# A change to a kernel

A Trainium2 kernel in raw Bass. Each change is traced through the code before it is run; then its result is given, and at the end why.

## The inputs

The reference program's inputs, by name, type and shape:

~~~text
L0_attn_a_x: float32 [8, 256, 128]
L0_attn_a_in_proj_w: float32 [512, 128]
L0_attn_a_in_proj_b: float32 [512]
L0_attn_a_conv_w: float32 [256, 1, 4]
L0_attn_a_conv_b: float32 [256]
L0_attn_a_x_proj_w: float32 [40, 256]
L0_attn_a_dt_proj_w: float32 [256, 8]
L0_attn_a_dt_proj_b: float32 [256]
L0_attn_a_A_log: float32 [256, 16]
L0_attn_a_D_param: float32 [256]
L0_attn_a_out_proj_w: float32 [128, 256]
L0_attn_a_out_proj_b: float32 [128]
L0_attn_b_W: float32 [384, 128]
L0_attn_b_b: float32 [384]
L0_ffn_w_qr: float32 [4, 128]
L0_ffn_w_kvr: float32 [4, 128]
L0_ffn_w_q: float32 [4, 512, 128]
L0_ffn_w_kv: float32 [4, 1024, 128]
L0_ffn_w_out: float32 [4, 128, 512]
L0_ffn_null_kv: float32 [2, 4, 8, 1, 64]
L0_ffn_null_token: float32 [1, 1, 128]
L1_attn_a_W_qk: float32 [128, 128]
L1_attn_a_W_v: float32 [128, 128]
L1_attn_a_alibi_slope: float32 [1]
L1_attn_b_w_attn: float32 [384, 128]
L1_attn_b_w_proj: float32 [128, 128]
L1_ffn_W_r: float32 [128, 128]
L1_ffn_W_k: float32 [128, 128]
L1_ffn_W_v: float32 [128, 128]
L1_ffn_mu_r: float32 [128]
L1_ffn_mu_k: float32 [128]
L2_attn_a_Wq: float32 [128, 128]
L2_attn_a_bq: float32 [128]
L2_attn_a_Wk: float32 [128, 128]
L2_attn_a_bk: float32 [128]
L2_attn_a_Wv: float32 [128, 128]
L2_attn_a_bv: float32 [128]
L2_attn_a_Wo: float32 [128, 128]
L2_attn_a_bo: float32 [128]
L2_attn_a_R: float32 [8, 8]
L2_attn_b_Wq: float32 [128, 128]
L2_attn_b_bq: float32 [128]
L2_attn_b_Wk: float32 [128, 128]
L2_attn_b_bk: float32 [128]
L2_ffn_router_w: float32 [128, 8]
L2_ffn_router_b: float32 [8]
L2_ffn_w1: float32 [8, 128, 512]
L2_ffn_b1: float32 [8, 512]
L2_ffn_w2: float32 [8, 512, 128]
L2_ffn_b2: float32 [8, 128]
L2_ffn_ow1: float32 [128, 512]
L2_ffn_ob1: float32 [512]
L2_ffn_ow2: float32 [512, 128]
L2_ffn_ob2: float32 [128]
L3_attn_a_Wq: float32 [1024, 128]
L3_attn_a_bq: float32 [1024]
L3_attn_a_Wk: float32 [1024, 128]
L3_attn_a_bk: float32 [1024]
L3_attn_a_Wv: float32 [1024, 128]
L3_attn_a_bv: float32 [1024]
L3_attn_a_Wo: float32 [128, 1024]
L3_attn_a_bo: float32 [128]
L3_attn_b_Wq: float32 [128, 128]
L3_attn_b_Wk: float32 [128, 128]
L3_attn_b_Wv: float32 [128, 128]
L3_attn_b_Wo: float32 [128, 128]
L3_ffn_in_proj_w: float32 [4, 384, 128]
L3_ffn_in_proj_b: float32 [4, 384]
L3_ffn_out_proj_w: float32 [4, 128, 128]
L3_ffn_out_proj_b: float32 [4, 128]
L3_ffn_ln1_w: float32 [4, 128]
L3_ffn_ln1_b: float32 [4, 128]
L3_ffn_lin1_w: float32 [4, 512, 128]
L3_ffn_lin1_b: float32 [4, 512]
L3_ffn_lin2_w: float32 [4, 128, 512]
L3_ffn_lin2_b: float32 [4, 128]
L3_ffn_ln2_w: float32 [4, 128]
L3_ffn_ln2_b: float32 [4, 128]
L3_ffn_gate_w: float32 [4, 128]
L3_ffn_gate_b: float32 [4]
~~~

## The kernel

This version passes the check below. Parts that the changes do not touch are left out, as marked.

~~~python
from contextlib import ExitStack
import concourse.bass as bass
import numpy as np
from concourse import mybir
F32 = mybir.dt.float32
BF16 = mybir.dt.bfloat16
ALU = mybir.AluOpType
ACT = mybir.ActivationFunctionType
AX_X = mybir.AxisListType.X
P = 128
B, T, D = 8, 256, 128
TT = T // P
# ... lines 13 to 26 left out
    def sem(self, name):
        s = self.nc.alloc_semaphore(f"{self.name}_{name}")
        self.sems.append(s)
        return s
# ... lines 31 to 37 left out
class Steps:
    def __init__(self, eng, sem):
        self.eng, self.sem, self.n = eng, sem, 0
# ... lines 41 to 43 left out
    def wait(self):
        self.eng.wait_ge(self.sem, self.n)
# ... lines 46 to 48 left out
    def restart(self):
        self.wait()
        self.eng.sem_clear(self.sem)
        self.n = 0
def layer_norm_stage(nc, g, name, big=None, have=0):
    first = TT * have
    groups = [range(t, min(t + 4, NT)) for t in range(first, NT, 4)]
    with Stage(nc, name) as st:
# ... lines 57 to 64 left out
        with nc.Block() as block:
# ... lines 66 to 75 left out
            def _(dve):
                for c in range(len(groups) + 1):
                    if c < len(groups):
                        for t in groups[c]:
                            dve.bn_stats(stats[:, t, :], g.x[:, t, :]).then_inc(stats_done, 1)
                        for t in groups[c]:
                            dve.wait_ge(stats_done, t - first + 1)
# ... lines 83 to 89 left out
            def _(pool):
# ... lines 91 to 93 left out
                for c, group in enumerate(groups):
                    tiles = slice(group[0], group[-1] + 1)
                    pool.wait_ge(aggr_done, group[-1] - first + 1)
# ... lines 97 to 101 left out
            def _(pe):
                for t in range(NT):
                    if t >= first:
                        pe.wait_ge(h_done, t - first + 1)
# ... lines 106 to 128 left out
class SlotPlan:
    H, HD, HP, NC = 16, 8, 4, 4
    KEYS = {None: ((0, 256), (0, 256)), "causal": ((0, 128), (0, 256)), "window": ((0, 128), (64, 256))}
    MASKED = {"causal": ((0, 128), (128, 256)), "window": ((0, 128), (64, 256))}
    QUERIES = {None: ((0, 256), (0, 256)), "causal": ((0, 256), (128, 256)), "window": ((0, 192), (128, 256))}
    def __init__(self, units, early, late, extra, mask=None, first=(), maxima=True):
        self.units, self.U, self.mask = units, units * self.NC, mask
        self.lag = 1 if mask is None else 2
        self.steps = range(-1, self.U + extra)
        self.tables = early, late
# ... lines 139 to 145 stand in the diff
            if maxima and u + 1 < self.U:
                order.append(("m", u + 1))
            order += self.late(u)
        self.number = {item: n for n, item in enumerate(order)}
    def items(self, u, table):
        unit, c = divmod(u, self.NC)
        return [(what, unit + rel) for what, rel in table.get(c, ()) if 0 <= unit + rel < self.units
                and (rel <= 0 or unit >= 0)]
    def early(self, u):
        return self.items(u, self.tables[0])
    def late(self, u):
        return self.items(u, self.tables[1])
    def at(self, kt):
        return slice(kt * self.n[0], kt * self.n[0] + self.n[kt])
    def pair(self, first, p):
        n = 2 * ((first + p) % 3)
        return slice(n, n + 2)
    def scores_at(self, u, p):
        return self.pair(4 * u - 2, p)
    def turned_at(self, u, p):
        return self.pair(4 * u + 4, p)
    def turns(self, u, c):
        r = u // self.NC + 2
        return r if 0 <= u < self.U and u % self.NC == c and r < self.units else None
    def behind(self, u, c, rel):
        r = u // self.NC - rel
        return r if u % self.NC == c and 0 <= r < self.units else None
    def ends(self, j):
        return j // self.NC if 0 <= j < self.U and j % self.NC == self.NC - 1 else None
class SlotSems:
    def __init__(self, st):
        self.zeroed = st.sem("zeroed")
        self.v_zeroed = st.sem("v_zeroed")
        self.qk_first = [st.sem(f"qk_first{c}") for c in range(4)]
        self.cut = st.sem("cut")
        self.x_mm = st.sem("x_mm")
        self.x_used = st.sem("x_used")
        self.stored = st.sem("stored")
        self.qk_in = st.sem("qk_in")
        self.scored = st.sem("scored")
# ... lines 186 to 195 left out
class BatchNorms:
    def __init__(self, st, first=0, name="ln"):
        self.first = first
# ... lines 199 to 207 left out
    def moments_dve(self, dve, g, r):
        n = r - self.first
        if n >= 2:
            dve.wait_ge(self.h_ready, n - 1)
        for t in range(TT):
            dve.bn_stats(self.stats[:, n % 2, t, :], g.x[:, TT * r + t, :]).then_inc(self.stats_done, 1)
        for t in range(TT):
            dve.wait_ge(self.stats_done, TT * n + t + 1)
            ins = dve.bn_aggr(self.mv[:, n % 2, t, :], self.stats[:, n % 2, t, :])
        ins.then_inc(self.var_ready, 1)
    def power_pool(self, pool, g, r):
        n = r - self.first
# ... lines 220 to 225 left out
    def apply_dve(self, dve, g, r):
        n = r - self.first
        dve.wait_ge(self.rstd_ready, n + 1)
        for t in range(TT):
            ins = dve.tensor_scalar(g.h[:, TT * r + t, :], g.x[:, TT * r + t, :], self.mv[:, n % 2, t, 0:1],
                                    self.rstd[:, n % 2, t:t + 1], ALU.subtract, ALU.mult)
        ins.then_inc(self.h_ready, 1)
    def rest_dve(self, dve, g):
        for r in range(self.first, min(self.first + 2, B)):
            self.moments_dve(dve, g, r)
        for r in range(self.first, B):
            self.apply_dve(dve, g, r)
            if r + 2 < B:
                self.moments_dve(dve, g, r + 2)
    def turn_pe(self, pe, g, r, to):
        if r >= self.first:
            pe.wait_ge(self.h_ready, r - self.first + 1)
# ... lines 243 to 247 left out
        self.qk = st.sb("qk", [P, 2, 2, a.NC, T])
# ... lines 249 to 261 left out
def slot_setup_pool(pool, a, b):
    pool.memset(b.negm[:], 0.0).then_inc(b.sems.zeroed, 1)
    pool.memset(b.qk[:, 1, 0, :, :], 0.0).then_inc(b.sems.zeroed, 1)
def slot_setup_act(act, g, a, b):
    for n in range(2):
        act.activation(b.qk[:, n, 1, :, :].rearrange("p c (t k) -> p (c t) k", t=TT),
                       g.ones[:].unsqueeze(1).to_broadcast([P, a.NC * TT, P]), ACT.Copy, scale=g.w("slot_one"))\
           .then_inc(b.sems.zeroed, 1)
def slot_setup_q_dve(dve, a, b):
    dve.memset(b.qk[:, 0, 0, :, :], 0.0).then_inc(b.sems.zeroed, 1)
def slot_setup_v_dve(dve, a, b):
    s = b.sems
    dve.memset(b.v[:], 0.0).then_inc(s.v_zeroed, 1)
    dve.wait_ge(s.v_zeroed, 1)
    dve.memset(b.v[:, :, :, :, a.HD:a.HD + 1], 1.0).then_inc(s.zeroed, 1)
def slot_wait_qk(eng, s, r, c):
    if r == 0:
        eng.wait_ge(s.qk_first[c], 64)
    elif c == 0:
        eng.wait_ge(s.qk_in, 64 * r)
def slot_store_sp(sp, a, b, scratch, r):
    s = b.sems
    sp.wait_ge(s.x_used, a.number[("qk", r)] + 1)
    if r == 0:
        sp.wait_ge(s.zeroed, 6)
        for c in range(a.NC):
            for h in range(a.HP):
                rows = 32 * c + a.HD * h
                sp.dma_start(b.qk[32 * h:32 * h + a.HD, 0, :, c, :], b.pk[rows:rows + a.HD, 0, :, :])\
                  .then_inc(s.qk_first[c], 16)
        return
    if r >= 3:
        slot_wait_qk(sp, s, r - 2, 0)
    sp.dma_start(scratch[r % 2], b.pk[:, r % 2, :, :].rearrange("p n t -> p (n t)")).then_inc(s.stored, 16)
    sp.wait_ge(s.stored, 16 * r)
    if r >= 2:
        sp.wait_ge(s.st_mm, 2 * a.NC * (r - 1))
    of = scratch[r % 2].rearrange("(c h e) (n t) -> h e n c t", c=a.NC, h=a.HP, n=2)
    for h in range(a.HP):
        sp.dma_start(b.qk[32 * h:32 * h + a.HD, r % 2, :, :, :], of[h]).then_inc(s.qk_in, 16)
def slot_x_pe(pe, a, b, item):
    n = a.number[item]
    if n:
        pe.wait_ge(b.sems.x_used, n)
def slot_front_pe(pe, a, b, h, item, wq, wk, wv):
# ... lines 307 to 313 left out
    last.then_inc(b.sems.x_mm, 1)
def slot_front_act(act, a, b, item, bq, bk, scale):
    s = b.sems
    what, r = item
    act.wait_ge(s.x_mm, a.number[item] + 1)
    if what == "qk":
        if r == 2:
            for c in range(a.NC):
                slot_wait_qk(act, s, 0, c)
        elif r >= 3:
            act.wait_ge(s.stored, 16 * (r - 2))
        act.activation(b.pk[:, r % 2, 0, :], b.X[:, 0:T], ACT.Identity, bias=bq, scale=scale)
        act.activation(b.pk[:, r % 2, 1, :], b.X[:, T:2 * T], ACT.Identity, bias=bk).then_inc(s.x_used, 1)
    else:
        if r == 0:
            act.wait_ge(s.zeroed, 6)
        act.activation(b.v[:, r % 2, :, :, 0:a.HD], b.X[:, 0:T].rearrange("p (t h e) -> p t h e", t=TT, h=a.H),
                       ACT.Copy).then_inc(s.x_used, 1)
def slot_scores_pe(pe, g, a, b, u):
    s = b.sems
    r, c = divmod(u, a.NC)
    slot_wait_qk(pe, s, r, c)
# ... lines 336 to 340 left out
    for t in range(TT):
        lo, hi = a.keys[t]
        for h in range(a.HP):
            rows = slice(32 * h, 32 * (h + 1))
            last = pe.matmul(S[h][:, t * T:t * T + hi - lo], b.qk[rows, r % 2, 0, c, t * P:(t + 1) * P],
                             b.qk[rows, r % 2, 1, c, lo:hi], start=(t == 0), stop=(a.mask is None and t == TT - 1),
                             skip_group_check=True, tile_position=(32 * h, 0))
            if a.mask is None and t == TT - 1 and h % 2:
                last.then_inc(s.scored, 1)
    if a.mask is not None:
        for h in range(a.HP):
            for t in range(TT):
                lo, hi = a.masked[t]
                at = t * T + lo - a.keys[t][0]
                last = pe.matmul(S[h][:, at:at + hi - lo], g.ident_bf[:], g.masks[a.mask][:, t, lo:hi],
                                 start=False, stop=(t == TT - 1), skip_group_check=True)
            if h % 2:
                last.then_inc(s.scored, 1)
def slot_turned_scores_pe(pe, a, b, u):
    s = b.sems
    r, c = divmod(u, a.NC)
    pe.wait_ge(s.x_used, a.number[("m", u)] + 1)
# ... lines 363 to 375 left out
def slot_pv_pe(pe, a, b, j):
    s = b.sems
    r, c = divmod(j, a.NC)
    if c == 0:
        pe.wait_ge(s.x_used, a.number[("v", r)] + 1)
    pe.wait_ge(s.expd if a.mask is None else s.masked, 2 * (j + 1))
# ... lines 382 to 390 left out
def slot_turn_max_pe(pe, g, a, b, u):
# ... lines 392 to 396 left out
    last.then_inc(s.x_mm, 1)
# ... lines 398 to 403 left out
def slot_turn_o_pe(pe, g, a, b, item):
# ... lines 405 to 409 left out
    last.then_inc(b.sems.x_mm, 1)
def slot_project_pe(pe, a, b, item, wo):
# ... lines 412 to 414 left out
    last.then_inc(b.sems.x_mm, 1)
# ... lines 416 to 423 left out
def slot_cut_pool(pool, a, b, u):
    s = b.sems
    for p in range(2):
# ... lines 427 to 430 left out
        if a.mask == "window":
# ... lines 432 to 438 left out
def slot_max_dve(dve, a, b, u, p):
    s = b.sems
    dve.wait_ge(s.scored, 2 * u + p + 1)
    S = b.R[:, a.scores_at(u, p), :]
    at = slice(64 * p + a.HD, 64 * p + a.HD + 33, 32)
    if a.mask is None:
# ... lines 445 to 452 left out
def slot_add_max_dve(dve, a, b, u):
    s = b.sems
    r, c = divmod(u, a.NC)
    dve.wait_ge(s.x_mm, a.number[("m", u)] + 1)
    dve.tensor_tensor(b.qA[:, u % 2, :], b.qk[:, r % 2, 0, c, :], b.X[:, 0:T], ALU.add).then_inc(s.x_used, 1)
def slot_norm_dve(dve, a, b, j):
# ... lines 459 to 462 left out
    dve.reciprocal(b.rden[:, j % 2, :, :], tk[:, :, :, a.HD]).then_inc(s.recip, 1)
    dve.wait_ge(s.recip, j + 1)
    dve.tensor_tensor(b.o[:, r % 2, :, 32 * c:32 * (c + 1)].rearrange("p t (h e) -> p t h e", h=a.HP),
                      tk[:, :, :, 0:a.HD],
                      b.rden[:, j % 2, :, :].unsqueeze(3).to_broadcast([P, TT, a.HP, a.HD]), ALU.mult)\
       .then_inc(s.o_norm, 1)
def slot_attention_stage(nc, g, name, W, scale, mask=None, project=False, have=0, leave=0):
# ... lines 470 to 476 stand in the diff
    with Stage(nc, name) as st:
        b = SlotBuffers(st, a)
        s = b.sems
        ln = BatchNorms(st, have)
        nx = BatchNorms(st, 0, "next")
        bqs = st.sb("bqs", [P, 1])
# ... lines 483 to 487 left out
        with nc.Block() as block:
# ... lines 489 to 493 left out
            def _(pool):
                for r in range(have, 2):
                    ln.power_pool(pool, g, r)
                slot_setup_pool(pool, a, b)
                for u in range(U + 2):
                    if u < U and mask is not None:
                        slot_cut_pool(pool, a, b, u)
                    if (r := a.turns(u, 1)) is not None and r >= have:
                        ln.power_pool(pool, g, r)
# ... lines 503 to 509 left out
                    if (r := a.behind(u, *POWER)) is not None and r < leave:
                        nx.power_pool(pool, g, r)
            @block.tensor
            def _(pe):
                def other(item):
                    if item[0] == "h":
                        slot_x_pe(pe, a, b, item)
                        ln.turn_pe(pe, g, item[1], b.X).then_inc(s.x_mm, 1)
                    elif item[0] in ("qk", "v"):
                        slot_front_pe(pe, a, b, hT[item[1]], item, wq, wk, wv)
                    elif item[0] == "t":
# ... lines 521 to 523 left out
                for item in a.first:
                    other(item)
                pe.wait_ge(s.zeroed, 6)
                for u in a.steps:
# ... lines 528 to 531 left out
                    for item in a.early(u):
# ... lines 533 to 539 left out
                    for item in a.late(u):
                        other(item)
            @block.scalar
            def _(act):
                def other(item):
                    if item[0] == "t":
                        act.wait_ge(s.x_mm, a.number[item] + 1)
                        act.activation(b.oT[:], b.X[:, 0:T], ACT.Copy).then_inc(s.x_used, 1)
                    elif item[0] == "h":
                        act.wait_ge(s.x_mm, a.number[item] + 1)
                        act.activation(hT[item[1]], b.X[:, 0:T], ACT.Copy).then_inc(s.x_used, 1)
                    elif item[0] != "y":
# ... lines 552 to 557 left out
                for item in a.first:
                    other(item)
                for u in a.steps:
                    if 0 <= u - a.lag < U:
                        slot_out_act(act, a, b, u - a.lag)
                    for item in a.early(u):
                        other(item)
                    if 0 <= u < U:
                        slot_exp_act(act, a, b, u, 0)
                        slot_exp_act(act, a, b, u, 1)
                    for item in a.late(u):
# ... lines 569 to 580 stand in the diff
                            slot_max_dve(dve, a, b, u + 1, p)
                    for item in a.early(u):
                        if item[0] == "y":
                            r = item[1]
                            dve.wait_ge(s.x_mm, a.number[item] + 1)
                            xb = g.x[:, TT * r:TT * r + TT, :]
                            dve.tensor_tensor(xb, xb, b.X[:, 0:T].rearrange("p (t d) -> p t d", t=TT), ALU.add)\
                               .then_inc(s.x_used, 1)
# ... lines 589 to 591 left out
                    if 0 <= j < U:
                        r, c = divmod(j, NC)
                        if c == 0 and r >= 2:
                            if project:
                                dve.wait_ge(s.x_mm, a.number[("t", r - 2)] + 1)
# ... lines 597 to 599 left out
                    if (r := a.turns(u, 1)) is not None and r >= have:
                        ln.moments_dve(dve, g, r)
                    if (r := a.turns(u, 2)) is not None and r >= have:
                        ln.apply_dve(dve, g, r)
                    if (r := a.behind(u, *MOMENTS)) is not None and r < leave:
                        if project:
                            dve.wait_ge(s.x_used, a.number[("y", r)] + 1)
                        else:
                            dve.wait_ge(x_done, r + 1)
                        nx.moments_dve(dve, g, r)
                    if (r := a.behind(u, *APPLY)) is not None and r < leave:
                        nx.apply_dve(dve, g, r)
class LinearSems:
    def __init__(self, st):
        names = ("zeroed", "v_zeroed", "x_mm", "x_used", "bent", "phi", "stored", "qk_in", "scored", "low_masked",
                 "high_copied", "high_masked", "pv", "oc_cp", "turned", "den", "recip", "o_norm")
        (self.zeroed, self.v_zeroed, self.x_mm, self.x_used, self.bent, self.phi, self.stored, self.qk_in, self.scored,
         self.low_masked, self.high_copied, self.high_masked, self.pv, self.oc_cp, self.turned, self.den, self.recip,
         self.o_norm) = [st.sem(n) for n in names]
        self.qk_first = [st.sem(f"qk_first{c}") for c in range(4)]
class LinearBuffers:
    def __init__(self, st, a):
        self.qk = st.sb("qk", [P, 2, 2, a.NC, T])
        self.pk = st.sb("pk", [P, 2, 2 * T])
        self.ex = st.sb("ex", [P, 2 * T])
        self.v = st.sb("v", [P, 2, TT, a.H, 32])
        self.sT = st.sb("sT", [P, a.lag + 1, a.HP, TT * a.n[0]])
        self.oc = st.sb("oc", [P, 2, T])
        self.rden = st.sb("rden", [P, 2, TT, a.HP])
        self.o = st.sb("o", [P, 2, TT, D])
        self.oT = st.sb("oT", [P, T])
        self.S = st.ps("S", [P, a.HP, 512])
        self.X = st.ps("X", [P, 512])
        self.O = st.ps("O", [P, 512])
        self.TK = st.ps("TK", [P, 512])
# ... lines 635 to 642 stand in the diff
        b = LinearBuffers(st, a)
        s = b.sems
        ln = BatchNorms(st, have)
        nx = BatchNorms(st, 0, "next")
        wq, wk, wv, wo = (g.w("L1b_" + n) for n in ("wq", "wk", "wv", "wo"))
        hT = [g.hT[:, r * T:(r + 1) * T] for r in range(B)]
        def diagonal(t, p):
            return t[:, 2 * p:2 * p + 2, :].rearrange("p h (k q) -> p (h k) q", k=TT)[:, :, 0:P]
        with nc.Block() as block:
            @block.sync
            def _(sp):
                for r in range(B):
                    sp.wait_ge(s.phi, r + 1)
                    if r == 0:
                        sp.wait_ge(s.zeroed, 3)
                        for c in range(NC):
                            for h in range(HP):
                                rows = 32 * c + a.HD * h
                                sp.dma_start(b.qk[32 * h:32 * h + a.HD, 0, :, c, :],
                                             b.pk[rows:rows + a.HD, 0, :].rearrange("p (n t) -> p n t", n=2))\
                                  .then_inc(s.qk_first[c], 16)
                        continue
                    if r >= 3:
                        slot_wait_qk(sp, s, r - 2, 0)
                    sp.dma_start(scratch[r % 2], b.pk[:, r % 2, :]).then_inc(s.stored, 16)
                    sp.wait_ge(s.stored, 16 * r)
                    if r >= 2:
                        sp.wait_ge(s.scored, 2 * NC * (r - 1))
                    of = scratch[r % 2].rearrange("(c h e) (n t) -> h e n c t", c=NC, h=HP, n=2)
                    for h in range(HP):
                        sp.dma_start(b.qk[32 * h:32 * h + a.HD, r % 2, :, :, :], of[h]).then_inc(s.qk_in, 16)
            @block.gpsimd
            def _(pool):
# ... lines 676 to 689 stand in the diff
            @block.tensor
            def _(pe):
                def other(item):
                    if item[0] == "h":
                        slot_x_pe(pe, a, b, item)
                        ln.turn_pe(pe, g, item[1], b.X).then_inc(s.x_mm, 1)
                    elif item[0] in ("qk", "v"):
                        slot_front_pe(pe, a, b, hT[item[1]], item, wq, wk, wv)
                    elif item[0] == "t":
                        slot_turn_o_pe(pe, g, a, b, item)
                    else:
                        slot_project_pe(pe, a, b, item, wo)
                def scores(u):
                    r, c = divmod(u, NC)
                    slot_wait_qk(pe, s, r, c)
                    if u >= 1:
                        pe.wait_ge(s.low_masked, u)
                        pe.wait_ge(s.high_copied, u)
                    for kt in range(TT):
                        lo, hi = a.queries[kt]
                        for h in range(HP):
                            rows = slice(32 * h, 32 * (h + 1))
                            last = pe.matmul(b.S[:, h, a.at(kt)],
                                             b.qk[rows, r % 2, 1, c, kt * P:(kt + 1) * P], b.qk[rows, r % 2, 0, c, lo:hi],
                                             start=True, stop=True, skip_group_check=True, tile_position=(32 * h, 0))
                            if kt == TT - 1 and h % 2:
                                last.then_inc(s.scored, 1)
                def values(j):
                    r, c = divmod(j, NC)
                    if c == 0:
                        pe.wait_ge(s.x_used, a.number[("v", r)] + 1)
                    pe.wait_ge(s.low_masked, j + 1)
# ... lines 722 to 738 left out
                for item in a.first:
                    other(item)
                for u in a.steps:
# ... lines 742 to 744 left out
                    for item in a.early(u):
# ... lines 746 to 750 left out
                    for item in a.late(u):
                        other(item)
            @block.scalar
            def _(act):
                def other(item):
                    what, r = item
                    if what == "y":
                        return
                    act.wait_ge(s.x_mm, a.number[item] + 1)
                    if what == "qk":
                        if r:
                            act.wait_ge(s.phi, r)
                        if r == 2:
                            for c in range(NC):
                                slot_wait_qk(act, s, 0, c)
                        elif r >= 3:
                            act.wait_ge(s.stored, 16 * (r - 2))
                        act.activation(b.ex[:], b.X[:], ACT.Exp).then_inc(s.bent, 1)
                        act.activation(b.pk[:, r % 2, :], b.X[:], ACT.Relu).then_inc(s.x_used, 1)
                    elif what == "v":
                        if r == 0:
                            act.wait_ge(s.zeroed, 3)
                        act.activation(b.v[:, r % 2, :, :, 0:a.HD],
                                       b.X[:, 0:T].rearrange("p (t h e) -> p t h e", t=TT, h=a.H), ACT.Copy)\
                           .then_inc(s.x_used, 1)
                    else:
                        to = b.oT[:] if what == "t" else hT[r]
                        act.activation(to, b.X[:, 0:T], ACT.Copy).then_inc(s.x_used, 1)
                for item in a.first:
                    other(item)
                for u in a.steps:
# ... lines 782 to 785 left out
                    for item in a.early(u):
                        other(item)
                    if 0 <= u < U:
                        act.wait_ge(s.scored, 2 * u + 2)
                        act.activation(b.sT[:, u % (a.lag + 1), 2:4, 0:a.width], b.S[:, 2:4, 0:a.width],
                                       ACT.Copy).then_inc(s.high_copied, 1)
                    for item in a.late(u):
                        other(item)
            @block.vector
            def _(dve):
                def phi(r):
                    dve.wait_ge(s.bent, r + 1)
                    dve.wait_ge(s.x_used, a.number[("qk", r)] + 1)
                    dve.scalar_tensor_tensor(out=b.pk[:, r % 2, :], in0=b.ex[:], scalar=1.0, in1=b.pk[:, r % 2, :],
                                             op0=ALU.min, op1=ALU.add).then_inc(s.phi, 1)
                def mask_low(u):
                    dve.wait_ge(s.scored, 2 * u + 1)
# ... lines 803 to 807 left out
                    ins.then_inc(s.low_masked, 1)
                def norm(j):
# ... lines 810 to 812 left out
                    dve.tensor_scalar(b.rden[:, j % 2, :, :], tk[:, :, :, a.HD], 1e-6, None, ALU.add).then_inc(s.den, 1)
                    dve.wait_ge(s.den, j + 1)
                    dve.reciprocal(b.rden[:, j % 2, :, :], b.rden[:, j % 2, :, :]).then_inc(s.recip, 1)
                    dve.wait_ge(s.recip, j + 1)
                    if c == 0 and r >= 2:
                        dve.wait_ge(s.x_mm, a.number[("t", r - 2)] + 1)
                    dve.tensor_tensor(b.o[:, r % 2, :, 32 * c:32 * (c + 1)].rearrange("p t (h e) -> p t h e", h=HP),
# ... lines 820 to 832 stand in the diff
                            dve.wait_ge(s.x_mm, a.number[("y", r)] + 1)
                            xb = g.x[:, TT * r:TT * r + TT, :]
                            dve.tensor_tensor(xb, xb, b.X[:, 0:T].rearrange("p (t d) -> p t d", t=TT), ALU.add)\
                               .then_inc(s.x_used, 1)
                    if 0 <= u < U:
                        mask_low(u)
                    if 0 <= u - a.lag < U:
                        norm(u - a.lag)
# ... lines 841 to 850 stand in the diff
                    if (r := a.behind(u, 2, 2)) is not None and r < leave:
                        nx.apply_dve(dve, g, r)
def encoder_stage(nc, g, name, have=0, leave=0):
    E, UNITS, NF = 4, 2 * B, 4
    early = {0: [("qk", 1)], 1: [("f1", -2)], 2: [("y", -1)], 3: [("f3", -2)]}
    late = {0: [("t1", -2)], 1: [("t", -1)], 2: [("f2", -2)], 3: [("v", 1)]}
    a = SlotPlan(UNITS, early, late, 14)
    U, NC = a.U, a.NC
    scale = a.HD ** -0.5
    scratch = nc.dram_tensor(f"{name}_scratch", (2, P, 2 * T), F32).ap()
    with Stage(nc, name) as st:
# ... lines 862 to 872 left out
        ln = BatchNorms(st, have)
# ... lines 874 to 914 left out
        with nc.Block() as block:
            @block.sync
            def _(sp):
# ... lines 918 to 931 left out
                for r in range(UNITS):
# ... lines 933 to 937 left out
                    if r + 2 < UNITS:
                        sp.wait_ge(s.x_mm, max(a.number[("v", r)], a.number[("qk", r)]) + 1)
                        sp.wait_ge(s.x_used, a.number[("qk", r)] + 1)
                        load(r + 2, "a")
            @block.gpsimd
            def _(pool):
                for r in range(have, min(have + 2, B)):
                    ln.power_pool(pool, g, r)
                slot_setup_pool(pool, a, b)
                for r in range(have + 2, B):
                    ln.power_pool(pool, g, r)
# ... lines 949 to 987 left out
            def _(pe):
                def other(item):
# ... lines 990 to 995 left out
                    elif what == "t":
                        slot_turn_o_pe(pe, g, a, b, item)
                    elif what == "y":
                        pe.wait_ge(b_in[r % 3], 16 * (r // 3 + 1))
                        slot_project_pe(pe, a, b, item, part(r, "wo"))
                    else:
# ... lines 1002 to 1017 left out
                        last.then_inc(s.x_mm, 1)
                for r in range(B):
                    if r >= 4:
                        pe.wait_ge(summed, r - 3)
                    ln.turn_pe(pe, g, r, b.R[:, r % 4, 0:T]).then_inc(turned, 1)
# ... lines 1023 to 1033 left out
                pe.wait_ge(s.zeroed, 6)
# ... lines 1035 to 1050 left out
            def _(act):
                def other(item):
# ... lines 1053 to 1060 left out
                    elif what in ("t", "t1", "f1", "f2"):
                        act.wait_ge(s.x_mm, a.number[item] + 1)
                        if what == "t":
                            act.wait_ge(b_in[r % 3], 16 * (r // 3 + 1))
                            act.activation(b.oT[:], b.X[:, 0:T], ACT.Identity, bias=part(r, "bv")).then_inc(s.x_used, 1)
                        elif what == "t1":
                            act.activation(x1T[:], b.X[:, 0:T], ACT.Copy).then_inc(s.x_used, 1)
                        else:
# ... lines 1069 to 1072 left out
                            ins.then_inc(s.x_used, 1)
# ... lines 1074 to 1093 left out
            def _(dve):
# ... lines 1095 to 1098 left out
                def pick(k):
                    of = masked if k else lg
# ... lines 1101 to 1131 left out
                def moments(n, of, stated):
                    for t in range(TT):
                        dve.bn_stats(stats[:, n, t, :], of[:, t, :]).then_inc(stats_done, 1)
# ... lines 1135 to 1139 left out
                for u in a.steps:
# ... lines 1141 to 1143 left out
                    for item in a.early(u):
                        what, r = item
                        if what == "y":
                            dve.wait_ge(hob_ready, r + 1)
                            dve.wait_ge(s.x_mm, a.number[item] + 1)
# ... lines 1149 to 1151 left out
                            dve.sem_inc(s.x_used, 1)
                        elif what == "f3":
# ... lines 1154 to 1156 left out
                            dve.wait_ge(s.x_mm, a.number[item] + 1)
# ... lines 1158 to 1160 left out
                            dve.sem_inc(s.x_used, 1)
# ... lines 1162 to 1165 left out
                    if (r := at_step(u, 3, -1)) is not None:
                        dve.wait_ge(rstd_ready, powers)
                        if r:
                            dve.wait_ge(x1b_ready, r)
                            dve.wait_ge(s.x_mm, a.number[("t1", r - 1)] + 1)
# ... lines 1171 to 1198 left out
def wide_attention_stage(nc, g, name, leave=0):
    H, HD = 16, 64
    NC = H * HD // P
    U = B * NC
# ... lines 1203 to 1211 left out
    with Stage(nc, name) as st:
# ... lines 1213 to 1226 left out
        (bias, bo_added, x_mm, x_used, scored, maxed, expd, recip, normed, turned, prT_cp, pv, oT_cp) = [
            st.sem(n) for n in ("bias", "bo_added", "x_mm", "x_used", "scored", "maxed", "expd", "recip", "normed",
# ... lines 1229 to 1232 left out
        with nc.Block() as block:
# ... lines 1234 to 1245 left out
            def _(pe):
                def use_bank(item):
                    n = number[item]
                    if n:
                        pe.wait_ge(x_used, n)
                for u in steps:
                    if 0 <= u < U:
                        pe.wait_ge(x_used, number[("qk", u)] + 1)
# ... lines 1254 to 1261 left out
                        last.then_inc(scored, 1)
                    w = u + FRONT
                    if w < U:
# ... lines 1265 to 1269 left out
                        last.then_inc(x_mm, 1)
# ... lines 1271 to 1281 left out
                    if w < U:
# ... lines 1283 to 1287 left out
                        last.then_inc(x_mm, 1)
                    j = u - PV
                    if 0 <= j < U:
                        pe.wait_ge(x_used, number[("v", j)] + 1)
# ... lines 1292 to 1300 left out
                    for item in projected(u):
# ... lines 1302 to 1310 left out
                        last.then_inc(x_mm, 1)
            @block.scalar
            def _(act):
                act.activation(bqs[:], bq, ACT.Copy, scale=scale).then_inc(bias, 1)
                for u in steps:
# ... lines 1316 to 1325 left out
                    if w < U:
                        act.wait_ge(x_mm, number[("v", w)] + 1)
                        act.activation(v[:, w % 6, :, :], X[:, 0:T].rearrange("p (t n) -> p t n", t=TT), ACT.Copy)\
                           .then_inc(x_used, 1)
# ... lines 1330 to 1337 left out
            def _(dve):
                dve.wait_ge(bias, 1)
                for u in steps:
# ... lines 1341 to 1344 left out
                    if 0 <= u < U:
                        dve.wait_ge(scored, u + 1)
# ... lines 1347 to 1349 left out
                    if w < U:
                        c = w % NC
                        dve.wait_ge(x_mm, number[("qk", w)] + 1)
                        dve.tensor_scalar(qT[:, w % 2, :], X[:, 0:T], scale, bqs[:, c:c + 1], ALU.mult, ALU.add)
                        dve.tensor_scalar(kT[:, w % 2, :], X[:, T:2 * T], bk[:, c:c + 1], None, ALU.add)\
                           .then_inc(x_used, 1)
# ... lines 1356 to 1359 left out
                    for item in projected(u):
# ... lines 1361 to 1363 left out
                        dve.wait_ge(x_mm, number[item] + 1)
                        xb = g.x[:, TT * b:TT * b + TT, :]
                        dve.tensor_tensor(xb, xb, X[:, 0:T].rearrange("p (t d) -> p t d", t=TT), ALU.add)\
                           .then_inc(x_used, 1)
# ... lines 1368 to 1450 left out
def kernel_attention_stage(nc, g, name):
    C = 512
    H, HD = 16, 8
    inv = HD ** -0.5
    with Stage(nc, name) as st:
        qk = st.sb("qk", [P, 2, NTOK])
# ... lines 1457 to 1614 left out
def moe_stage(nc, g, name, big=None, have=0):
# ... lines 1616 to 1623 left out
    with Stage(nc, name) as st:
# ... lines 1625 to 1642 left out
        with Stage(nc, name + "r") as sr:
            ln = BatchNorms(sr, have)
# ... lines 1645 to 1725 left out
        with Stage(nc, name + "e") as se:
            H = se.ps("H", [P, 2, C])
# ... lines 1728 to 2032 left out
def mamba_stage(nc, g, name):
# ... lines 2034 to 2036 left out
    N = STATE
    ROWS = 80
    ax, az = g.w("m_in_w"), g.w("m_in_b")
    with Stage(nc, name) as st:
# ... lines 2041 to 2176 left out
        with Stage(nc, name + "s") as ss:
# ... lines 2178 to 2198 left out
            with nc.Block() as block:
                @block.tensor
                def _(pe):
# ... lines 2202 to 2219 left out
                    for q in range(Q + 2):
# ... lines 2221 to 2231 left out
                        if j >= 0:
                            first, last_ = j % N == 0, j % N == N - 1
# ... lines 2234 to 2372 left out
def routed_attention_stage(nc, g, name, big=None, have=0, leave=0):
    plan = RoutedPlan()
    U, NB, G, H, DH, NQ, NK = plan.UNITS, plan.NB, plan.G, 8, 64, 128, 64
    ROWS = B * 2 * G
    wq, wk, wv, wo = g.big("r_wq"), g.big("r_wk"), g.big("r_wv"), g.big("r_wo")
    with Stage(nc, name) as st:
# ... lines 2379 to 2383 left out
        with Stage(nc, name + "r") as sr:
            ln = BatchNorms(sr, have)
# ... lines 2386 to 2390 left out
            mask = sr.sb("mask", [ROWS, T])
# ... lines 2392 to 2793 left out
        self.masks = {m: sb(f"mask_{m}", [P, TT, T], BF16) for m in ("causal", "window")}
# ... lines 2795 to 2802 left out
def load_stage(nc, g):
    with Stage(nc, "load") as st:
        x_in, zero, made, w_in = st.sem("x_in"), st.sem("zero"), st.sem("made"), st.sem("w_in")
        with nc.Block() as block:
            @block.sync
            def _(sp):
                sp.dma_start(g.x[:], g.a["x"].rearrange("b (t p) d -> p (b t) d", p=P)).then_inc(x_in, 16)
                n, first = g.W.shape[1], g.first_columns
# ... lines 2811 to 2857 left out
LAYERS = ["L0_attn_a", "L0_ffn", "L0_attn_b", "L0_ffn", "L1_attn_a", "L1_ffn", "L1_attn_b", "L1_ffn",
          "L2_attn_a", "L2_ffn", "L2_attn_b", "L2_ffn", "L3_attn_a", "L3_ffn", "L3_attn_b", "L3_ffn"]
OWN_NORM = ("L1_attn_b", "L0_ffn", "L2_ffn", "L0_attn_b", "L2_attn_b", "L3_attn_b", "L3_ffn")
LEFT = {"L0_ffn": 6, "L0_attn_b": 7, "L1_attn_b": 7, "L2_attn_b": 7, "L3_attn_a": 7, "L3_ffn": 7, "L3_attn_b": 7}
def build_program(nc, weights, a, layers=range(16)):
    with ExitStack() as stack:
# ... lines 2864 to 2868 left out
        for n in layers:
# ... lines 2870 to 2877 left out
            have = LEFT.get(LAYERS[n - 1], 0) if n and n - 1 in layers else 0
# ... lines 2879 to 3054 left out
    for to, of in (("ob", "out_proj_b"), ("b2", "lin2_b"), ("n1w", "ln1_w"), ("n1b", "ln1_b"),
                   ("n2w", "ln2_w"), ("n2b", "ln2_b")):
# ... lines 3057 to 3072 left out
~~~

## The check

Each version is built for the chip and then run in the instruction-level simulator with its race detector on. The run must end, and the outputs must be finite and agree with the reference within bounds. A version can fail by a data race, a semaphore race, a deadlock, NaN or inf, wrong values, a read of memory that it has not written, or a refusal by the build. The simulator fills memory that was never written with NaN and refuses most reads of bytes that still belong to an earlier tile.

## Change 1, to the kernel above

~~~diff
--- before.py
+++ after.py
@@ -139,7 +139,7 @@
         self.keys, self.queries, self.masked = self.KEYS[mask], self.QUERIES[mask], self.MASKED.get(mask)
         self.n = [hi - lo for lo, hi in self.queries]
         self.width = sum(self.n)
-        self.first = list(first) + [("qk", 0), ("v", 0)]
+        self.first = list(first) if first else [("qk", 0), ("v", 0)]
         order = self.first[:]
         for u in self.steps:
             order += self.early(u)
@@ -470,7 +470,7 @@
     early, late = {0: [("qk", 1)], 1: [("v", 1)]}, {3: [("h", 2)]}
     if project:
         early[3], late[2] = [("y", -1)], [("t", -1)]
-    a = SlotPlan(B, early, late, 4, mask, [("h", 0), ("h", 1)])
+    a = SlotPlan(B, early, late, 4, mask, [("h", 0), ("qk", 0), ("v", 0), ("h", 1)])
     U, NC = a.U, a.NC
     MOMENTS, POWER, APPLY = ((0, 2), (0, 2), (2, 2)) if project else ((2, 1), (3, 1), (0, 2))
     scratch = nc.dram_tensor(f"{name}_scratch", (2, P, 2 * T), F32).ap()
@@ -569,12 +569,15 @@
                         other(item)
             @block.vector
             def _(dve):
-                for r in range(have, 2):
-                    ln.moments_dve(dve, g, r)
+                if have < 1:
+                    ln.moments_dve(dve, g, 0)
                 slot_setup_q_dve(dve, a, b)
-                for r in range(have, 2):
-                    ln.apply_dve(dve, g, r)
+                if have < 1:
+                    ln.apply_dve(dve, g, 0)
                 slot_setup_v_dve(dve, a, b)
+                if have < 2:
+                    ln.moments_dve(dve, g, 1)
+                    ln.apply_dve(dve, g, 1)
                 for u in a.steps:
                     if u + 1 < U:
                         for p in range(2):
@@ -635,8 +638,8 @@
         self.sems = LinearSems(st)
 def linear_attention_stage(nc, g, name, have=0, leave=0):
     early = {2: [("t", -1)], 3: [("y", -1)]}
-    late = {0: [("qk", 1)], 1: [("v", 1)], 3: [("h", 2)]}
-    a = SlotPlan(B, early, late, 5, "causal", [("h", 0), ("h", 1)], maxima=False)
+    late = {0: [("v", 1)], 1: [("h", 2)], 2: [("qk", 2)]}
+    a = SlotPlan(B, early, late, 5, "causal", [("h", 0), ("qk", 0), ("v", 0), ("h", 1), ("qk", 1)], maxima=False)
     U, NC, HP = a.U, a.NC, a.HP
     scratch = nc.dram_tensor(f"{name}_scratch", (2, P, 2 * T), F32).ap()
     with Stage(nc, name) as st:
@@ -676,14 +679,14 @@
                 for r in range(have, 2):
                     ln.power_pool(pool, g, r)
                 pool.memset(b.qk[:, 1, :, :, :], 0.0).then_inc(s.zeroed, 1)
-                for u in range(U + 1):
-                    if u < U:
+                for u in range(-1, U + 1):
+                    if 0 <= u < U:
                         pool.wait_ge(s.high_copied, u + 1)
                         m = diagonal(b.sT[:, u % (a.lag + 1), :, :], 1)
                         pool.affine_select(out=m, in_=m, compare_op=ALU.is_ge, fill=0.0, base=0,
                                            pattern=[[0, 2 * TT], [1, P]], channel_multiplier=-1)\
                             .then_inc(s.high_masked, 1)
-                    if (r := a.turns(u, 1)) is not None and r >= have:
+                    if (r := a.behind(u, 3, -3)) is not None and r >= have:
                         ln.power_pool(pool, g, r)
                     if (r := a.behind(u, 0, 2)) is not None and r < leave:
                         nx.power_pool(pool, g, r)
@@ -820,13 +823,18 @@
                                       tk[:, :, :, 0:a.HD],
                                       b.rden[:, j % 2, :, :].unsqueeze(3).to_broadcast([P, TT, HP, a.HD]), ALU.mult)\
                        .then_inc(s.o_norm, 1)
-                for r in range(have, 2):
-                    ln.moments_dve(dve, g, r)
+                if have < 1:
+                    ln.moments_dve(dve, g, 0)
                 dve.memset(b.qk[:, 0, :, :, :], 0.0).then_inc(s.zeroed, 1)
-                for r in range(have, 2):
-                    ln.apply_dve(dve, g, r)
+                if have < 1:
+                    ln.apply_dve(dve, g, 0)
                 slot_setup_v_dve(dve, a, b)
+                if have < 2:
+                    ln.moments_dve(dve, g, 1)
                 phi(0)
+                if have < 2:
+                    ln.apply_dve(dve, g, 1)
+                phi(1)
                 for u in a.steps:
                     for what, r in a.early(u):
                         if what == "y":
@@ -841,10 +849,10 @@
                     for what, r in a.late(u):
                         if what == "qk":
                             phi(r)
-                    if (r := a.turns(u, 1)) is not None and r >= have:
+                    if (r := a.behind(u, 0, -2)) is not None and r >= max(have, 2):
+                        ln.apply_dve(dve, g, r)
+                    if (r := a.behind(u, 3, -3)) is not None and r >= have:
                         ln.moments_dve(dve, g, r)
-                    if (r := a.turns(u, 2)) is not None and r >= have:
-                        ln.apply_dve(dve, g, r)
                     if (r := a.behind(u, 0, 2)) is not None and r < leave:
                         dve.wait_ge(s.x_used, a.number[("y", r)] + 1)
                         nx.moments_dve(dve, g, r)
~~~

### Trace

1. The hunks, in the diff's order.
 - `SlotPlan.first`: a passed list is now used whole; an empty one falls back to `qk 0, v 0`.
 - `slot_attention_stage` plan: order `h0, qk0, v0, h1`, all through bank `b.X` with `x_mm`/`x_used`.
 - Its vector setup: moments and apply of unit 1 move behind `slot_setup_v_dve`; `zeroed`, `var_ready`, `h_ready`.
 - `linear_attention_stage` plan: `v` goes to late 0, `h 2` to late 1, `qk 2` to late 2; `qk1` joins `first`. Touches `b.qk`, `b.pk`, `b.ex`, `b.v`, `phi`, `stored`, `qk_in`.
 - Its pool loop starts at -1; power goes to `behind(u, 3, -3)`.
 - Its vector setup: unit 1 is split around `phi(0)`, and `phi(1)` is added.
 - Its vector loop: apply at `behind(u, 0, -2)`, moments at `behind(u, 3, -3)`.

2. `first`. The encoder passes none, so it keeps `qk0, v0`. The two other printed callers pass full lists. `number` follows `order`, which starts with `first`, and PE and ACT both walk `a.first`. Numbers for slot attention: h0=0, qk0=1, v0=2, h1=3. No item is lost or doubled.

3. Does slot attention setup deadlock, with have=0? DVE: moments 0, q memset, apply 0 (`rstd_ready` 1), v memsets, moments 1, apply 1 (`rstd_ready` 2). Pool: power 0, power 1, then its two memsets. ACT's v0 waits `zeroed` 6, which needs pool past power 1, which needs moments 1. DVE waits for nothing from ACT before moments 1. PE's h1 needs `x_used` 3 and `h_ready` 2; both arrive. For have 6 or 7 every new `if` is false. This closes.

4. Unit 1's layer norm there: n=1 waits `stats_done` 3 and 4, after unit 0 brought it to 2. The slots `mv[:, 1]` and `mv[:, 0]` are distinct. Clean.

5. Linear setup. Numbers: h0=0, qk0=1, v0=2, h1=3, qk1=4. `phi(0)` waits `bent` 1 and `x_used` 2; both come from ACT's qk0, which needs only h0. ACT's v0 waits `zeroed` 3: the pool memset behind power 1 (moments 1 stands before `phi(0)`), DVE's q memset and the v setup. h1 needs apply 1, after `phi(0)`. ACT's qk1 waits `phi` 1 before overwriting `b.ex`; `phi(1)` waits `bent` 2 and `x_used` 5. No cycle.

6. Norm schedule. At u=-1, `behind(-1, 3, -3)` gives r=-1+3=2: moments 2 waits `h_ready` 1, and the pool does power 2 at its new u=-1. At u=0 `behind(0, 0, -2)` gives r=2: apply 2. h2 is late at u=1. At u=3 come moments 3, apply at u=4. Last: moments 7 at u=19, apply at u=20. With have=7, `max(have, 2)` keeps only 7. At u=3 the pool first masks 3, waiting `high_copied` 4 from ACT step 3, so DVE step 4 can proceed. Closed.

7. All items present? `late` gives v1 at u=0, h2 at 1, qk2 at 2; a middle unit, 3: v4 at 12, h5 at 13, qk5 at 14; last: v7 at 24, h7 at 21, qk7 at 22. Complete.

8. Is `b.v[:, (r+1) % 2]` still read when v(r+1) lands one step earlier, late at u=4r? The old reader is `values(4r-1)`. The step in which PE calls `values` stands in unprinted lines 742 to 750. ACT waits `x_mm` for v(r+1), and the Trainium skill's TensorE page says that matmuls complete in program order, so the write is safe if `values(4r-1)` is issued by step 4r. The printed lines do not decide it.

9. `b.pk` and `b.ex`. ACT's qk2 waits `phi` 2 and all four `qk_first`, so the DMAs out of `pk[:, 0]` are done. qk3 at u=6 waits `stored` 16, the store of unit 1. Later units use `stored, 16 * (r - 2)`. These hold.

10. `b.qk` and `qk_in`. SP for r=1: `phi` 2, store 1, `stored` 16, four loads, each `then_inc(s.qk_in, 16)`, total 64. SP for r=2: `phi` 3, store 2, `stored` 32, `scored` 8, four more loads on the same `qk_in`. PE's wait in `scores(4)` is `eng.wait_ge(s.qk_in, 64 * r)`, so 64. Must the loads of unit 1 have landed before those of unit 2 are issued?

11. Old schedule: qk2 was late at u=4, number after the items around `scores(4)`. If PE issued `scores(4)` by step 4 before the late items, its wait for `qk_in` 64 preceded qk2's matmul, hence `bent`, `phi` 3 and the loads of unit 2. ACT copies the high half of `scores(4)` in step 4 before its late items, and DVE masks the low half before its late `phi`, which confirms this order: `phi(2)` followed `mask_low(4)`.

12. New schedule: qk2 is late at u=2. `phi(2)` on DVE follows `mask_low(2)`, and `scored` 8 is reached by `scores(3)`. For c=1..3 `slot_wait_qk` with r=0 waits only `qk_first`. So SP reaches the second set of loads with no wait on `qk_in` at all: `if r >= 3` skips it for r=2. Does `stored` 32 order the earlier loads? The DMA page of the Trainium skill says that completion is not FIFO per issuing engine, and that two DMAs through one engine are not ordered in their writes. To the checker it likely does not order their increments of `qk_in`.

13. So the increments of up to eight DMAs may stand unordered on `qk_in`, with a possible 128, while `scores(4)` waits for 64. To the checker, increments of unit 2's loads can meet it with part of unit 1's increments missing. The same DMA page warns that two DMAs in flight on one semaphore can let a wait pass early. Middle trip, r=5: SP waits `qk_in` 64*3=192, then `scored` 32 (`scores(15)`), then loads unit 5; unit 4's loads need `qk_in` 256, on which nothing has waited. Last, r=7: waits 320, while unit 6 needs 384. The flaw repeats each unit. SP's `slot_wait_qk(sp, s, 1, 0)` at r=3 is ambiguous likewise.

14. Slot attention keeps qk(r+1) at early 0 with its waits, and the encoder is unmoved; this weakness belongs to the linear stage.

15. Weighing. Deadlock and unwritten reads close. The v-buffer move is undecided by printed lines. The `qk_in` ambiguity follows from the printed waits and is present on every schedule as a missing order, even if timing usually hides it in the values. The forecast is a semaphore race on `qk_in`; the main doubt is whether the detector treats DMAs of one queue as ordered.

Verdict before the run: it fails with a semaphore race (chance of passing: 27 in 100).

### Result

The version failed with a semaphore race.

~~~text
SemaphoreRace: SP (I-13260) increments semaphore 108:s6_qk_in from 64 to 80 and is not ordered after PE (I-13548)'s wait for it >= 64, which can be met by SP (I-13252) (incremented it to 16), SP (I-13253) (incremented it to 32), SP (I-13254) (incremented it to 48), SP (I-13255) (incremented it to 64) and also by SP (I-13253) (incremented it to 32), SP (I-13254) (incremented it to 48), SP (I-13255) (incremented it to 64) and this update: on hardware the wait may pass after either.
~~~

## Trying a fix

Step 13 found this fault. I-13252 to I-13255 are unit 1's four loads, bringing s6_qk_in to 64; I-13260 is unit 2's first load, taking it to 80. I-13548 is PE's wait in scores(4). SP must first see the preceding unit's full count.

~~~diff
--- before.py
+++ after.py
@@ -672,4 +672,5 @@
                     if r >= 2:
                         sp.wait_ge(s.scored, 2 * NC * (r - 1))
+                        slot_wait_qk(sp, s, r - 1, 0)
                     of = scratch[r % 2].rearrange("(c h e) (n t) -> h e n c t", c=NC, h=HP, n=2)
                     for h in range(HP):
~~~

SP now waits for 64 * (r - 1) before unit r's loads, so their increments follow all that scores(4 * r - 4) counts. The awaited loads are already issued, so no deadlock arises. The same order covers SP's own wait for unit r - 2. The doubt is the earlier overwrite of b.v: values(4 * r - 1) is likely issued by step 4 * r, but that line is left out. Passing is favoured. Chance of passing: 84 in 100.

The patched version failed with a data race.

~~~text
RaceCondition: Single-core race (core 0)
WRITE(s6_v) without proper synchronization with prior op READ(s6_v) which is PE instruction #4473, but this WRITE is only synchronized with PE instructions through #4472.
Prior Instruction I-13573 :  PE Matmult wait:S[s6_oc_cp]>=3 out=[dt.float32@s6_O_set:[[512, 32], [1, 256]]] in=[dt.float32@s6_sT_set:[[6144, 128], [1, 256]], dt.float32@s6_v_set+384:[[2048, 128], [1, 32]]] start_tensor_calc=True stop_tensor_calc=False tile_size=(128, 32) tile_position=(0, 0) 
Current Instruction I-14439 : ACT Activation wait:S[s6_x_mm]>=9 out=[dt.float32@s6_v_set:[[2048, 128], [32, 32], [1, 8]]] in=[dt.float32@s6_X_set:[[512, 128], [1, 256]], 0, 1, 0] func=ActivationFunctionType.Copy  update:S[s6_x_used]++1
~~~

### A second try, on top of the first

The first fault is gone; a race it hid now shows. I-14439 waits for s6_x_mm 9. The numbers are h0=0, qk0=1, v0=2, h1=3, qk1=4, v1=5, h2=6, qk2=7, v2=8, so it is ACT's copy of v2, late at u=4, into slot 0 of b.v. I-13573 reads offset 384 of that slot, head 12, thus c=3 of unit 0: it belongs to values(3). PE instruction #4473 is that read, and x_mm covers PE only through #4472, so values(3) comes after v2's matmul; likely PE issues values(u - 2) in step u. Moving v(r+1) from late 1 to late 0 set this off. The slot must stay untouched until values(4r - 1), likely in step 4r + 1 ahead of the late items. Only that entry returns to late 1; the norm, h and qk stay early.

~~~diff
--- before.py
+++ after.py
@@ -639,5 +639,5 @@
 def linear_attention_stage(nc, g, name, have=0, leave=0):
     early = {2: [("t", -1)], 3: [("y", -1)]}
-    late = {0: [("v", 1)], 1: [("h", 2)], 2: [("qk", 2)]}
+    late = {1: [("v", 1), ("h", 2)], 2: [("qk", 2)]}
     a = SlotPlan(B, early, late, 5, "causal", [("h", 0), ("qk", 0), ("v", 0), ("h", 1), ("qk", 1)], maxima=False)
     U, NC, HP = a.U, a.NC, a.HP
~~~

With v2 late at u=5, its matmul likely follows values(3), so ACT's x_mm wait covers the read. Numbering moves on every engine together; v1 and h2 share bank X in list order through x_used. values(4), likely in step 6, still finds v1 ready, and qk2 still follows h2. No buffer grows and SP's new wait is untouched. The remaining risk is the left-out PE order or another hidden race. Chance of passing: 88 in 100.

The patched version passed the check.

The passing run confirms both patches together; the first failed alone, the second was not run alone, and no chip ran them. SP's new wait cures the `qk_in` fault. Returning v to late 1 cures the `b.v` race and gives up that part of the change. The first forecast's "likely issued by step 4 * r" was a guess at a left-out line, and the second message speaks against it. The second try's step numbers also rest on left-out lines.

## Why change 1 failed

A `>=` wait for a count of DMA increments is safe only if an increment it did not count is ordered after the wait, or after the increments it counted. The Trainium skill's DMA page gives the reason: later DMAs' increments can fill a shared count. Before the change the first order held: ACT's copy of `scores(4)` precedes its late qk2, so PE's wait had passed before unit 2's loads. The repair supplies the second order. Not run on a chip.

The second fault has its own rule: a slot that another engine reads may be overwritten only after a wait or a barrier that covers its last read. `x_mm` covers PE's earlier matmuls in program order, and none issued later. Before the change v(r+1) stood at late 1, in step 4r+1, behind the `values` that read the same slot of `b.v` last.

The trace in hindsight. The forecast was right. Steps 10 to 12 decided it, and the counts of step 13's further trips hold (192, 256, 320, 384). Step 11 leaned on left-out PE lines but closed the gap with ACT's printed order. Step 8 left `b.v` open and did not use the printed `lag` of 2: `norm(u - a.lag)` handles 4r-1 at step 4r+1, a hint that `values(4r-1)` may also come after the late items of step 4r. The first result did not settle that; the second showed the race, so step 15's undecided point was a real second fault. The first result settles the doubt about same-queue DMAs: the checker does not treat their semaphore increments as ordered.

To carry over. When a producer is scheduled earlier, check for each cumulative DMA semaphore that the consumer's wait for one batch still precedes the next batch's issue, or that the next batch's issue is ordered after the full completion of the earlier batch, for example by a wait of the issuer. SP's issue order alone gives neither order, and a wait on another semaphore helps only if it carries one of them, as the wait on `phi` did before the change. Check also that the slot written earlier has had its last read, and that the writer's wait covers it.
